# A change to a kernel

A Trainium2 kernel in raw Bass. Each change is traced through the code before it is run; then its result is given, and at the end why.

## The reference

~~~python
import numpy as np
import jax
import jax.numpy as jnp
def _softmax(x, axis=-1):
    return jax.nn.softmax(x, axis=axis)
def _gelu(x):
    return jax.nn.gelu(x, approximate=True)
def _silu(x):
    return jax.nn.silu(x)
def _sigmoid(x):
    return jax.nn.sigmoid(x)
def _layernorm(x, axis=-1, eps=1e-05):
    m = jnp.mean(x, axis=axis, keepdims=True)
    v = jnp.var(x, axis=axis, keepdims=True)
    return (x - m) / jnp.sqrt(v + eps)
def _scatter_add(tgt, idx, src, axis=0):
    return tgt.at[idx].add(src)
def _segment_sum(src, seg, n):
    return jax.ops.segment_sum(src, seg, n)
kernel_name = 'mk_gnn_resnorm_d2_gnn_r8_771559'
def setup_inputs(seed: int=0):
    np.random.seed(seed)
    _w = jnp.asarray
    def _rec_inputs():
        import jax
        import jax.numpy as jnp
        _gk = jax.random.key(seed)
        x = -0.0003713 + 1 * jax.random.normal(jax.random.fold_in(_gk, 1), (12500, 128), jnp.float32)
        _s = jax.random.randint(jax.random.fold_in(_gk, 2), (100000,), 0, 12500, jnp.int32)
        _d = jax.random.randint(jax.random.fold_in(_gk, 3), (100000,), 0, 12500, jnp.int32)
        _loop = jnp.arange(12500, dtype=jnp.int32)
        src = jnp.concatenate([_s, _d, _loop])
        dst = jnp.concatenate([_d, _s, _loop])
        _o = jnp.argsort(dst, stable=True)
        src = src[_o]
        dst = dst[_o]
        edge_type_16 = jax.random.randint(jax.random.fold_in(_gk, 12), (212500,), 0, 16, jnp.int32)
        return (x, src, dst, edge_type_16)
    x, src, dst, edge_type_16 = _rec_inputs()
    def _L0_gnn_setup():
        import jax, jax.numpy as jnp
        import numpy as np
        N_NODES = 12500
        N_EDGES = 400000
        IN_FEAT = 128
        OUT_FEAT = 128
        NUM_RELS = 16
        NUM_BASES = 8
        key = jax.random.key(seed)
        ks = jax.random.split(key, 7)
        x = jax.random.normal(ks[0], (N_NODES, IN_FEAT), dtype=jnp.float32)
        src = jax.random.randint(ks[1], (N_EDGES,), 0, N_NODES, dtype=jnp.int64)
        dst = jax.random.randint(ks[2], (N_EDGES,), 0, N_NODES, dtype=jnp.int64)
        etypes = jax.random.randint(ks[3], (N_EDGES,), 0, NUM_RELS, dtype=jnp.int64)
        gain = float(np.sqrt(2.0))
        limit_w = gain * float(np.sqrt(6.0 / (IN_FEAT + OUT_FEAT)))
        weight = jax.random.uniform(ks[4], (NUM_BASES, IN_FEAT, OUT_FEAT), dtype=jnp.float32, minval=-limit_w, maxval=limit_w)
        limit_c = float(np.sqrt(6.0 / (NUM_RELS + NUM_BASES)))
        w_comp = jax.random.uniform(ks[5], (NUM_RELS, NUM_BASES), dtype=jnp.float32, minval=-limit_c, maxval=limit_c)
        h_bias = jnp.zeros((OUT_FEAT,), dtype=jnp.float32)
        return {'x': x, 'weight': weight, 'w_comp': w_comp, 'h_bias': h_bias, 'src': src, 'dst': dst, 'etypes': etypes}
    _L0_gnn_all = _L0_gnn_setup()
    _L0_gnn_in = {k: v for k, v in _L0_gnn_all.items() if k in ('weight', 'w_comp', 'h_bias')}
    del _L0_gnn_all
    def _L1_gnn_setup():
        import jax, jax.numpy as jnp
        import numpy as np
        N_NODES = 12500
        N_EDGES = 200000
        D_IN = 128
        D_OUT = 128
        key = jax.random.key(seed)
        k1, k2, k3, k4, k5 = jax.random.split(key, 5)
        feat = jax.random.normal(k1, (N_NODES, D_IN), dtype=jnp.float32)
        W_neigh = jax.random.normal(k2, (D_IN, D_OUT), dtype=jnp.float32) * (1.0 / np.sqrt(D_IN))
        W_self = jax.random.normal(k3, (D_IN, D_OUT), dtype=jnp.float32) * (1.0 / np.sqrt(D_IN))
        b_self = jnp.zeros((D_OUT,), dtype=jnp.float32)
        src = jax.random.randint(k4, (N_EDGES,), 0, N_NODES, dtype=jnp.int32)
        dst = jnp.sort(jax.random.randint(k5, (N_EDGES,), 0, N_NODES, dtype=jnp.int32))
        return {'feat': feat, 'W_neigh': W_neigh, 'W_self': W_self, 'b_self': b_self, 'src': src, 'dst': dst}
    _L1_gnn_all = _L1_gnn_setup()
    _L1_gnn_in = {k: v for k, v in _L1_gnn_all.items() if k in ('W_neigh', 'W_self', 'b_self')}
    del _L1_gnn_all
    return {'x': x, 'src': src, 'dst': dst, 'edge_type_16': edge_type_16, 'L0_gnn_weight': _L0_gnn_in['weight'], 'L0_gnn_w_comp': _L0_gnn_in['w_comp'], 'L0_gnn_h_bias': _L0_gnn_in['h_bias'], 'L1_gnn_W_neigh': _L1_gnn_in['W_neigh'], 'L1_gnn_W_self': _L1_gnn_in['W_self'], 'L1_gnn_b_self': _L1_gnn_in['b_self']}
def reference(x, src, dst, edge_type_16, L0_gnn_weight, L0_gnn_w_comp, L0_gnn_h_bias, L1_gnn_W_neigh, L1_gnn_W_self, L1_gnn_b_self):
    import jax
    import jax.numpy as jnp
    def _L0_gnn_ref(x, weight, w_comp, h_bias, src, dst, etypes):
        import jax, jax.numpy as jnp
        import numpy as np
        N_NODES = 12500
        N_EDGES = 400000
        IN_FEAT = 128
        OUT_FEAT = 128
        NUM_RELS = 16
        NUM_BASES = 8
        W = jnp.einsum('rb,bio->rio', w_comp, weight)
        h = jnp.einsum('ni,rio->rno', x, W)
        msg = h[etypes, src]
        node_repr = jax.ops.segment_sum(msg, dst, num_segments=N_NODES)
        node_repr = node_repr + h_bias
        return node_repr
    def _L1_gnn_ref(feat, W_neigh, W_self, b_self, src, dst):
        import jax, jax.numpy as jnp
        import numpy as np
        N_NODES = 12500
        N_EDGES = 200000
        D_IN = 128
        D_OUT = 128
        n = feat.shape[0]
        deg = jax.ops.segment_sum(jnp.ones_like(dst, dtype=feat.dtype), dst, num_segments=n)
        deg = jnp.maximum(deg, 1.0)
        agg = jax.ops.segment_sum(feat[src], dst, num_segments=n)
        h_neigh = agg / deg[:, None] @ W_neigh
        h_self = feat @ W_self + b_self
        return h_self + h_neigh
    x = _layernorm(x + _L0_gnn_ref(x, L0_gnn_weight, L0_gnn_w_comp, L0_gnn_h_bias, src, dst, edge_type_16), axis=-1)
    x = _layernorm(x + _L1_gnn_ref(x, L1_gnn_W_neigh, L1_gnn_W_self, L1_gnn_b_self, src, dst), axis=-1)
    return x
_drawn_inputs = setup_inputs
def setup_inputs(seed=0):
    import zlib
    import numpy as np
    out = dict(_drawn_inputs(seed))
    spreads = {'L0_gnn_h_bias': (0.0, 0.322), 'L1_gnn_b_self': (0.0, 0.1)}
    factors = {}
    for name, (base, spread) in spreads.items():
        noise = np.random.default_rng([zlib.crc32(name.encode()), seed]).standard_normal(out[name].shape)
        drawn = base * np.exp(spread * noise) if base else spread * noise
        out[name] = jnp.asarray(drawn.astype(out[name].dtype))
    for name, factor in factors.items():
        out[name] = (out[name] * factor).astype(out[name].dtype)
    return out
~~~

## The kernel

This version passes the check below. Parts that the changes do not touch are left out, as marked.

~~~python
import concourse.bass as bass
from concourse import mybir
from contextlib import ExitStack
F32 = mybir.dt.float32
I32 = mybir.dt.int32
ALU = mybir.AluOpType
ACT = mybir.ActivationFunctionType
AX = mybir.AxisListType.X
DVE_ONLY = [mybir.EngineType.DVE]
P = 128
WIN = 16
CPG = 8
UNROLL = 8
SLOTS = 8
AHEAD = 4
TPH = 4
QUAD = TPH * P
LAST = 3
LAG = 3
FAR = 65536.0
EPS = 1e-5
def gnn_kernel(nc, x_in, src, dst, etype, weight, w_comp, h_bias, w_neigh, w_self, b_self, x1_rows, out):
    n_nodes, d = x_in.shape
    (n_edges,) = src.shape
    n_bases = weight.shape[0]
    n_rels = w_comp.shape[0]
    assert d == P and n_rels * CPG == P and weight.shape[1] == d and weight.shape[2] == d
    group_edges = CPG * P
    full_chunks = n_edges // P
    rest_edges = n_edges - full_chunks * P
    etiles = -(-n_edges // (P * P))
    chunks = etiles * P
    groups = chunks // CPG
    bodies = groups // UNROLL
    last_tile_chunks = full_chunks - (etiles - 1) * P
    assert 0 < last_tile_chunks < P and rest_edges > 0 and groups % UNROLL == 0
    last_group = groups - 1
    last_group_chunks = full_chunks - last_group * CPG
    assert 0 < last_group_chunks < CPG
    ntiles = -(-n_nodes // P)
    full_ntiles = n_nodes // P
    rest_nodes = n_nodes - full_ntiles * P
    tiles_p = -(-ntiles // UNROLL) * UNROLL
    nodes_p = tiles_p * P
    nbodies = tiles_p // UNROLL
    assert nodes_p >= n_nodes + WIN and rest_nodes > 0 and tiles_p == TPH * bodies
    last_quad = n_nodes // QUAD
    HALF = UNROLL // 2
    ctx = ExitStack()
    with ctx:
        def sb(name, shape, dt=F32):
            return ctx.enter_context(nc.sbuf_tensor(name, shape, dt))
        def pb(name, shape):
            return ctx.enter_context(nc.psum_tensor(name, shape, F32))
        def sem(name):
            return ctx.enter_context(nc.semaphore(name))
        acc = sb("acc", [P, 2, nodes_p])
        xin = sb("xin", [P, 2, TPH, d])
        xout = sb("xout", [P, 2, TPH, d])
# ... lines 60 to 93 left out
        def first_layer(words):
            taken[0] += words
            assert taken[0] <= nodes_p
            return acc[:, 1, taken[0] - words:taken[0]]
        a = first_layer(2 * CPG * n_bases * WIN).rearrange("p (u c b n) -> p u c b n", u=2, c=CPG, b=n_bases)
# ... lines 99 to 149 left out
                self.xt_ready = sem(f"q_xt_ready{n}")
                self.product = sem(f"q_product{n}")
                self.deg = sem(f"q_deg{n}")
                self.rdeg = sem(f"q_rdeg{n}")
                self.added = sem(f"q_added{n}")
                self.bn = sem(f"q_bn{n}")
                self.stats = sem(f"q_stats{n}")
                self.std = sem(f"q_std{n}")
                self.rstd = sem(f"q_rstd{n}")
                self.factors = sem(f"q_factors{n}")
                self.norm = sem(f"q_norm{n}")
                self.zeroed = sem(f"q_zeroed{n}")
                self.stored = sem(f"q_stored{n}")
                self.stored_late = sem(f"q_stored_late{n}")
                self.all = range(self.step_v.num, self.stored_late.num + 1)
        w1 = Sweep("_o1")
        first_in = w1.gathered
        s_first = sem("s_first")
        s_firstf = sem("s_firstf")
        s_firstt = sem("s_firstt")
        s_trr = sem("s_trr")
        s_relc = sem("s_relc")
        s_set = sem("s_set")
        s_pad = sem("s_pad")
        s_ids = sem("s_ids")
        s_w = sem("s_w")
        s_const = sem("s_const")
        s_blk0 = sem("s_blk0")
        s_bias = sem("s_bias")
        s_pl = sem("s_pl")
        s_dl = sem("s_dl")
        s_al = sem("s_al")
        s_srcf = sem("s_srcf")
        s_relf = sem("s_relf")
        s_lo = sem("s_lo")
        s_tr = sem("s_tr")
        s_trc = sem("s_trc")
        s_rowp = sem("s_rowp")
        quads = [(q, min(TPH, etiles - q)) for q in range(0, etiles, TPH)]
        with nc.Block() as block:
            @block.sync
            def _(sp):
                sp.dma_start(src_i[:, 0, :], src[0:P * P].rearrange("(p e) -> p e", e=P)).then_inc(s_first, 16)
                sp.wait_ge(s_pad, 2)
                for dram, tile, t0 in ((dst, dst_i, 0), (src, src_i, 1)):
                    sp.dma_start(tile[:, t0:etiles - 1, :],
                                 dram[t0 * P * P:(etiles - 1) * P * P].rearrange("(t p e) -> p t e", p=P, e=P)).then_inc(s_ids, 16)
                    sp.dma_start(tile[0:last_tile_chunks, etiles - 1, :],
                                 dram[(etiles - 1) * P * P:full_chunks * P].rearrange("(p e) -> p e", e=P)).then_inc(s_ids, 16)
                    sp.dma_start(tile[last_tile_chunks:last_tile_chunks + 1, etiles - 1, 0:rest_edges],
                                 dram[full_chunks * P:n_edges].rearrange("(p e) -> p e", p=1)).then_inc(s_ids, 16)
                    if tile is dst_i:
                        sp.dma_start(bias_col[:, :], h_bias.rearrange("(p o) -> p o", o=1)).then_inc(s_bias, 16)
                sp.dma_start(wb, weight.rearrange("b i o -> i b o")).then_inc(s_w, 16)
                sp.dma_start(wn[:, :], w_neigh).then_inc(s_w, 16)
                sp.dma_start(ws[:, :], w_self).then_inc(s_w, 16)
                sp.dma_start(bself[0:1, :], b_self.rearrange("(p o) -> p o", p=1)).then_inc(s_w, 16)
                sp.wait_ge(s_blk0, 1)
                for c in range(CPG):
                    sp.dma_start(wc_blk[c * n_rels:(c + 1) * n_rels, c, :], w_comp).then_inc(s_w, 16)
            @block.gpsimd
            def _(pool):
                nc.gpsimd.iota(lane_i[:, :], pattern=[[1, WIN]], base=0, channel_multiplier=0).then_inc(s_const, 1)
                nc.gpsimd.iota(part_i[:, :], pattern=[[0, 1]], base=0, channel_multiplier=1).then_inc(s_const, 1)
                nc.gpsimd.iota(due_i[:, :], pattern=[[2 * QUAD, etiles]], base=(1 - LAG) * QUAD,
                               channel_multiplier=0).then_inc(s_const, 1)
                nc.gpsimd.memset(ident[:, :], 0.0).then_inc(s_pl, 1)
                pool.wait_ge(s_pl, 1)
                nc.gpsimd.affine_select(out=ident[:, :], in_=ident[:, :], compare_op=ALU.not_equal, fill=1.0, base=0,
                                        pattern=[[-1, P]], channel_multiplier=1).then_inc(s_const, 1)
                nc.gpsimd.memset(wc_blk[:, :, :], 0.0).then_inc(s_blk0, 1)
                nc.gpsimd.memset(src_t[:, chunks:chunks + SLOTS * CPG], 0).then_inc(s_const, 1)
                pool.wait_ge(w1.idx_ready, 1)
                for s in range(AHEAD):
                    for c in range(CPG):
                        pool.indirect_dma_start(
                            out=rows[:, s, c, :], out_offset=None, in_=x_in,
                            in_offset=bass.IndirectOffsetOnAxis(ap=idx[:, s, c:c + 1], axis=0)).then_inc(first_in[s], 16)
            @block.scalar
            def _(act):
                act.wait_ge(s_first, 16)
                nc.scalar.copy(work3, src_i[:, 0, :]).then_inc(s_firstf, 1)
                act.wait_ge(s_firstt, 1)
                nc.scalar.copy(idx[:, :, :].rearrange("p s c -> p (s c)"), tps[0][:, 0, 0:SLOTS * CPG]).then_inc(w1.idx_ready, SLOTS)
                act.wait_ge(s_ids, 96)
                nc.scalar.copy(work0, src_i).then_inc(s_srcf, 1)
                act.wait_ge(s_bias, 16)
                part = nodes_p // len(quads)
                for k, (q, m) in enumerate(quads):
                    act.wait_ge(s_tr, k + 1)
                    nc.scalar.copy(src_t[:, q * P:(q + m) * P], tps[0][:, 0:m, :]).then_inc(s_trc, 1)
                    nc.scalar.copy(acc[:, 0, k * part:(k + 1) * part], bias_col[:, 0:1].to_broadcast([P, part])).then_inc(s_set, 1)
                act.wait_ge(s_dl, 1)
                nc.scalar.activation(std[:, 0:1], onesm[:, 0:1], ACT.Sqrt).then_inc(s_al, 1)
                act.wait_ge(s_al, 1)
                act.wait_ge(s_set, len(quads))
            @block.vector
            def _(dve):
# ... lines 248 to 272 left out
                dve.wait_ge(s_dl, 9)
                nc.vector.tensor_scalar(lo, lo, float(n_nodes), None, ALU.min).then_inc(s_lo, 1)
                dve.wait_ge(s_lo, 1)
                nc.vector.tensor_tensor(work2, work1, lo.unsqueeze(2).to_broadcast([P, etiles, P]),
# ... lines 277 to 309 left out
            def _(pe):
                pe.wait_ge(s_const, 4)
                pe.wait_ge(s_firstf, 1)
                nc.tensor.transpose(tps[0][:, 0, :], work3, ident[:, :]).then_inc(s_firstt, 1)
                pe.wait_ge(w1.idx_ready, SLOTS)
                pe.wait_ge(s_relf, 1)
                pe.wait_ge(s_srcf, 1)
                for k, (q, m) in enumerate(quads):
                    if k:
                        pe.wait_ge(s_relc, k)
                    for j in range(m):
                        last = nc.tensor.transpose(tps[1][:, j, :], work2[:, q + j, :], ident[:, :])
                    last.then_inc(s_trr, 1)
                    if k == 0:
                        for j in range(m):
                            last = nc.tensor.transpose(tps[0][:, j, :], work0[:, q + j, :], ident[:, :])
                        last.then_inc(s_tr, 1)
                pe.wait_ge(s_lo, 2)
                for k, (q, m) in enumerate(quads):
                    if k >= 2:
                        pe.wait_ge(s_relc, len(quads) + k - 1)
                    for j in range(m):
                        last = nc.tensor.matmul(lbank[k % 2][0:1, j, :], lo[:, q + j:q + j + 1], ident[:, :],
                                                start=True, stop=True)
                    last.then_inc(s_rowp, 1)
                pe.wait_ge(s_relc, 2 * len(quads) - 1)
                nc.tensor.matmul(lbank[0][0:1, 0, :], wide, ident[:, :], start=True, stop=True)
                nc.tensor.matmul(lbank[0][0:1, 1, :], late[:, 0:1], ident[:, :], start=True, stop=True).then_inc(s_rowp, 1)
                for k, (q, m) in enumerate(quads):
                    if k:
                        pe.wait_ge(s_trc, k)
                        for j in range(m):
                            last = nc.tensor.transpose(tps[0][:, j, :], work0[:, q + j, :], ident[:, :])
                        last.then_inc(s_tr, 1)
        nc.all_engine_barrier()
        span_v = nc.values_load(span[0:1, 0:1], min_val=0, max_val=n_nodes - 1,
                                skip_runtime_bounds_check_because="a difference of two node numbers")
        in_order = nc.values_load(span[0:1, 1:2], min_val=0, max_val=1,
                                  skip_runtime_bounds_check_because="a comparison's result")
        def gather_groups(pool, w, table, first=0):
            def body(i, us):
                for u in us:
# ... lines 352 to 357 left out
                    for c in range(real):
                        pool.indirect_dma_start(
                            out=rows[:, s, c, :], out_offset=None, in_=table,
                            in_offset=bass.IndirectOffsetOnAxis(ap=idx[:, s, c:c + 1], axis=0)
                        ).then_inc(w.gathered[s], 16 if c < real - 1 else 16 * (CPG - real + 1))
            body(0, range(first, UNROLL))
            with pool.Fori(1, bodies - 1) as i:
                body(i, range(UNROLL))
            body(bodies - 1, range(UNROLL))
        def gather_in_line(pool, w, table, first=0):
            for g in range(first, groups):
                if g >= SLOTS:
                    pool.wait_ge(w.z_done, g - SLOTS + 1 + 2)
                pool.sem_inc(w.turn, 1)
                real = last_group_chunks + 1 if g == last_group else CPG
                for c in range(real):
                    k = g * CPG + c
                    pool.indirect_dma_start(
                        out=rows[:, g % SLOTS, c, :], out_offset=None, in_=table,
                        in_offset=bass.IndirectOffsetOnAxis(ap=src_t[:, k:k + 1], axis=0)
                    ).then_inc(w.gathered[g % SLOTS], 16 if c < real - 1 else 16 * (CPG - real + 1))
        def forget_gathers(pool, w):
# ... lines 380 to 388 left out
        def rows_in(pe, w, i, u):
            pe.wait_ge(w.gathered[u % SLOTS], (i * (UNROLL // SLOTS) + u // SLOTS + 1) * 16 * CPG)
# ... lines 391 to 394 left out
        def add_group(dve, w, i, u, ready, kinds):
            _, starts = nc.values_load_multi_w_load_instructions(
                base[0:1, bass.ds((i * UNROLL + u) * CPG, CPG)], engines=DVE_ONLY, min_val=0, max_val=n_nodes,
                skip_runtime_bounds_check_because="clamped to the number of nodes, and acc is padded")
            dve.wait_ge(ready, i * UNROLL + u + 1 + 2)
            dve.wait_ge(w.group_added, i * UNROLL + u + 2)
            for c in range(CPG):
                target = acc[:, 0:kinds, bass.ds(starts[c], WIN)]
                if c:
                    dve.wait_ge(w.rmw, i * (UNROLL * (CPG - 1)) + u * (CPG - 1) + c)
                add = nc.vector.tensor_tensor(target, target, yps[u % 2][:, 0:kinds, c, :], ALU.add)
                add.then_inc(w.rmw if c < CPG - 1 else w.group_added, 1)
# ... lines 407 to 411 left out
        def load_relations_by_body(sp, w):
# ... lines 413 to 419 left out
            def last_half():
# ... lines 421 to 425 left out
                sp.wait_ge(w.relations_tail, 16)
                relations(bodies - 1, 1, HALF - 1)
                g0 = last_group * group_edges
                sp.dma_start(erep[0:part, 1, HALF - 1, :],
                             etype[g0:e0].rearrange("(c e) -> c e", e=P).unsqueeze(1)
                             .to_broadcast([last_group_chunks, n_rels, P])).then_inc(w.relations_in[1], 16)
            def load(i):
                first = isinstance(i, int) and i == 0
                last = isinstance(i, int) and i == bodies - 1
                for h in range(2):
                    if not first:
                        sp.wait_ge(w.eoh_ready, i * 2 + h - 1)
                    if last and h:
                        last_half()
                    else:
                        relations(i, h, HALF)
# ... lines 442 to 495 left out
        def plain_sums(pe, w, i, u):
# ... lines 497 to 504 left out
            last.then_inc(w.z_done, 1)
        def load_rows(sp, n, k, table):
            sp.wait_ge(n.added, k + 1)
            sp.dma_start(xin[:, 0], table[bass.ds(k * QUAD, QUAD), :].rearrange("(t p) f -> p t f", p=P)
                         ).then_inc(n.loaded, 16)
        def load_late_rows(sp, n, table):
            k = last_quad - 1
            sp.dma_start(xin[:, 1], table[k * QUAD:(k + 1) * QUAD, :].rearrange("(t p) f -> p t f", p=P)
                         ).then_inc(n.loaded_late, 16)
        def load_last_rows(sp, n, table, after):
            sp.wait_ge(n.added, after + 2)
            sp.dma_start(xin[:, 0, 0, :], table[last_quad * QUAD:full_ntiles * P, :]).then_inc(n.loaded, 16)
            sp.dma_start(xin[0:rest_nodes, 0, 1, :], table[full_ntiles * P:n_nodes, :]).then_inc(n.loaded, 16)
        def stage_sums(act, n, k, m=TPH):
            act.wait_ge(n.product, k + 1)
            nc.scalar.copy(stage[:, 0:m], acc[:, 0, bass.ds(k * QUAD, m * P)]).then_inc(n.staged, 1)
# ... lines 521 to 530 left out
        def turn_sums(pe, n, k, m=TPH):
            pe.wait_ge(n.added, k + 1)
            pe.wait_ge(n.staged, k + 1)
            for j in range(m):
                last = nc.tensor.transpose(tps[1][:, j, :], stage[:, j, :], ident[:, :])
            last.then_inc(n.product, 1)
        def turn_x1(pe, n, k, loaded, count, s=0, m=TPH):
            pe.wait_ge(n.xt_ready, k + 1)
            pe.wait_ge(loaded, count)
            for j in range(m):
                last = nc.tensor.transpose(tps[0][:, j, :], xin[:, s, j, :], ident[:, :])
            last.then_inc(n.turned, 1)
        def copy_x1t(act, n, k, m=TPH):
            act.wait_ge(n.product, k + 1)
            act.wait_ge(n.turned, k + 1)
            nc.scalar.copy(xt[:, 0:m, :], tps[0][:, 0:m, :]).then_inc(n.xt_ready, 1)
# ... lines 547 to 555 left out
        def free_rows_out(dve, n, k):
            dve.wait_ge(n.stored, (k + 1) * 16)
        def add_rows(dve, n, k, loaded, count, s=0, m=TPH):
            dve.wait_ge(n.product, k + 2)
            dve.wait_ge(loaded, count)
            nc.vector.tensor_tensor(xout[:, s, 0:m], xin[:, s, 0:m], tps[1][:, 0:m, :], ALU.add).then_inc(n.added, 1)
        def tile_stats(dve, n, k, s=0, m=TPH):
            dve.wait_ge(n.added, k + 2)
            dve.sem_inc(n.step_v, 1)
            for j in range(m):
                last = nc.vector.bn_stats(stats[:, 0, j, :], xout[:, s, j, :])
            last.then_inc(n.bn, 1)
            dve.wait_ge(n.bn, k + 1)
            dve.sem_inc(n.step_v, 1)
            for j in range(m):
                last = nc.vector.bn_aggr(mv[:, j, :], stats[:, 0, j, :])
            last.then_inc(n.stats, 1)
        def roots(act, n, k):
            act.wait_ge(n.stats, k + 1)
            nc.scalar.activation(std[:, :], mv[:, :, 1], ACT.Sqrt, bias=epst[:, 0:1], scale=1.0).then_inc(n.std, 1)
        def tile_factors(dve, n, k):
            dve.wait_ge(n.norm, k + 1)
            dve.wait_ge(n.std, k + 1)
            nc.vector.reciprocal(rstd[:, :], std[:, :]).then_inc(n.rstd, 1)
            dve.wait_ge(n.rstd, k + 1)
            nc.vector.scalar_tensor_tensor(out=shift[:, :], in0=mv[:, :, 0], scalar=-1.0, in1=rstd[:, :],
                                           op0=ALU.mult, op1=ALU.mult).then_inc(n.factors, 1)
        def normalise(act, n, k, s=0, m=TPH):
            act.wait_ge(n.factors, k + 1)
            act.sem_inc(n.step_a, 1)
            for j in range(m):
                last = nc.scalar.activation(xout[:, s, j, :], xout[:, s, j, :], ACT.Identity, bias=shift[:, j:j + 1],
                                            scale=rstd[:, j:j + 1])
            last.then_inc(n.norm, 1)
        def store_rows(sp, n, k, table):
            sp.wait_ge(n.norm, k + 2)
            sp.dma_start(table[bass.ds(k * QUAD, QUAD), :].rearrange("(t p) f -> p t f", p=P),
                         xout[:, 0]).then_inc(n.stored, 16)
        def store_late_rows(sp, n, table):
            k = last_quad - 1
            sp.wait_ge(n.norm, k + 2)
            sp.dma_start(table[k * QUAD:(k + 1) * QUAD, :].rearrange("(t p) f -> p t f", p=P),
                         xout[:, 1]).then_inc(n.stored_late, 16)
        def store_last_rows(sp, n, table):
            sp.wait_ge(n.norm, last_quad + 2)
            sp.dma_start(table[last_quad * QUAD:full_ntiles * P, :], xout[:, 0, 0, :]).then_inc(n.stored_late, 16)
            sp.dma_start(table[full_ntiles * P:n_nodes, :], xout[0:rest_nodes, 0, 1, :]).then_inc(n.stored_late, 16)
        assert full_ntiles == last_quad * TPH + 1
        w2 = Sweep("_o2")
        n1, n2 = Norm("_o1"), Norm("_o2")
        with nc.If(in_order):
            degrees_zero = sem("degrees_zero")
            last_tiles = ntiles - last_quad * TPH
            late_quad = last_quad - 1
            assert bodies - LAG == late_quad
            with nc.Block() as block:
                @block.sync
                def _(sp):
                    load = load_relations_by_body(sp, w1)
                    for i in range(LAG + 1):
                        load(i)
                    load_rows(sp, n1, 0, x_in)
                    load_late_rows(sp, n1, x_in)
                    for i in range(LAG + 1, bodies - 1):
                        load(i)
                        load_rows(sp, n1, i - LAG, x_in)
                        store_rows(sp, n1, i - LAG - 1, x1_rows)
                    load(bodies - 1)
                    load_rows(sp, n1, late_quad - 1, x_in)
                    store_rows(sp, n1, late_quad - 2, x1_rows)
                    load_last_rows(sp, n1, x_in, late_quad - 1)
                    store_rows(sp, n1, late_quad - 1, x1_rows)
                    store_late_rows(sp, n1, x1_rows)
                    store_last_rows(sp, n1, x1_rows)
                    sp.wait_ge(n1.stored, (late_quad + 1) * 16)
                    sp.wait_ge(n1.stored_late, 48)
                    load_rows(sp, n2, 0, x1_rows)
                    load_late_rows(sp, n2, x1_rows)
                    for k in range(0, late_quad - 1):
                        load_rows(sp, n2, k + 1, x1_rows)
                        store_rows(sp, n2, k, out)
                    load_last_rows(sp, n2, x1_rows, late_quad - 1)
                    store_rows(sp, n2, late_quad - 1, out)
                    store_late_rows(sp, n2, out)
                    store_last_rows(sp, n2, out)
                    sp.wait_ge(n2.stored, (late_quad + 1) * 16)
                    sp.wait_ge(n2.stored_late, 48)
                @block.gpsimd
                def _(pool):
                    gather_in_line(pool, w1, x_in, first=AHEAD)
                    pool.wait_ge(n1.stored, (late_quad + 1) * 16)
                    pool.wait_ge(n1.stored_late, 48)
                    pool.sem_inc(w1.turn, 1)
                    gather_in_line(pool, w2, x1_rows[0:n_nodes, :])
                @block.scalar
                def _(act):
                    act.sem_inc(w1.z_copied, 2)
                    act.sem_inc(n1.norm, 1)
                    def layer1(i, quads_too, end=False):
                        k = i - LAG
                        for u in range(UNROLL):
                            if u == UNROLL - LAST + 1 and end:
                                roots(act, n1, late_quad)
                            copy_sums(act, w1, i, u, False)
                            if u == UNROLL - LAST + 1 and end:
                                normalise(act, n1, late_quad, 1)
                            if not quads_too:
                                continue
                            if u == 0:
                                act.wait_ge(w1.group_added, i * UNROLL + 2)
                                stage_sums(act, n1, k)
                            if u == 3:
                                roots(act, n1, k)
                            if u == 5:
                                normalise(act, n1, k)
                            if u == UNROLL - LAST and end:
                                act.wait_ge(w1.group_added, groups - LAST + 2)
                                stage_sums(act, n1, late_quad)
                    for i in range(0, LAG):
                        layer1(i, False)
                    for i in range(LAG, bodies - 1):
                        layer1(i, True)
                    layer1(bodies - 1, True, end=True)
                    act.wait_ge(w1.group_added, groups + 2)
                    stage_sums(act, n1, last_quad, last_tiles)
                    roots(act, n1, last_quad)
                    normalise(act, n1, last_quad, 0, last_tiles)
                    act.sem_inc(n2.xt_ready, 1)
                    act.sem_inc(n2.norm, 1)
                    act.wait_ge(n1.norm, last_quad + 2)
                    act.sem_inc(n1.start, 1)
                    def layer2(i, quads_too, end=False):
                        k = i - LAG
                        for u in range(UNROLL):
                            if u == 1 and quads_too:
                                copy_x1t(act, n2, k)
                            if u == 5 and quads_too:
                                roots(act, n2, k)
                            if u == 6 and quads_too:
                                normalise(act, n2, k)
                            if u == UNROLL - LAST and end:
                                copy_x1t(act, n2, late_quad)
                            if u == UNROLL - 1 and end:
                                roots(act, n2, late_quad)
                    for i in range(0, LAG):
                        layer2(i, False)
                    for i in range(LAG, bodies - 1):
                        layer2(i, True)
                    layer2(bodies - 1, True, end=True)
                    normalise(act, n2, late_quad, 1)
                    copy_x1t(act, n2, last_quad, last_tiles)
                    roots(act, n2, last_quad)
                    normalise(act, n2, last_quad, 0, last_tiles)
                @block.vector
                def _(dve):
                    dve.sem_inc(w1.a_ready, 1)
                    dve.sem_inc(w1.group_added, 2)
                    dve.sem_inc(n1.added, 1)
                    dve.sem_inc(n1.stored, 16)
                    def zero_quad(k):
                        nc.vector.tensor_copy(acc[:, 0, bass.ds(k * QUAD, QUAD)],
                                              zero[:, 0:1].to_broadcast([P, QUAD])).then_inc(n1.zeroed, 1)
                    def layer1(i, quads_too, end=False):
                        k = i - LAG
                        for u in range(UNROLL):
                            scale_onehot(dve, w1, i, u)
                            if u == UNROLL - LAST + 2 and end:
                                tile_factors(dve, n1, late_quad)
                            if u:
                                add_group(dve, w1, i, u - 1, w1.y_done, 1)
                            if u == 2 and quads_too:
                                free_rows_out(dve, n1, k)
                                add_rows(dve, n1, k, n1.loaded, (k + 1) * 16)
                                zero_quad(k)
                                tile_stats(dve, n1, k)
                            if u == 4 and quads_too:
                                tile_factors(dve, n1, k)
                            if u == UNROLL - LAST + 1 and end:
                                add_rows(dve, n1, late_quad, n1.loaded_late, 16, 1)
                                zero_quad(late_quad)
                                tile_stats(dve, n1, late_quad, 1)
                        add_group(dve, w1, i, UNROLL - 1, w1.y_done, 1)
                    dve.sem_inc(n1.start, 1)
                    for i in range(0, LAG):
                        layer1(i, False)
                    for i in range(LAG, bodies - 1):
                        layer1(i, True)
                    layer1(bodies - 1, True, end=True)
                    dve.wait_ge(n1.stored, (late_quad + 1) * 16)
                    add_rows(dve, n1, last_quad, n1.loaded, (late_quad + 2) * 16, 0, last_tiles)
                    tile_stats(dve, n1, last_quad, 0, last_tiles)
                    tile_factors(dve, n1, last_quad)
                    zero_quad(last_quad)
                    nc.vector.memset(acc[:, 1, :], 0.0).then_inc(degrees_zero, 1)
                    dve.wait_ge(degrees_zero, 1)
                    dve.wait_ge(n1.norm, last_quad + 2)
                    dve.sem_inc(w2.group_added, 2)
                    dve.sem_inc(n2.added, 1)
                    dve.sem_inc(n2.stored, 16)
                    def layer2(i, quads_too, end=False):
                        k = i - LAG
                        for u in range(UNROLL):
                            plain_onehot(dve, w2, i, u)
                            if u:
                                add_group(dve, w2, i, u - 1, w2.z_done, 2)
                            if u == 1 and quads_too:
                                stage_means(dve, n2, k)
                            if u == 4 and quads_too:
                                free_rows_out(dve, n2, k)
                                add_rows(dve, n2, k, n2.loaded, (k + 1) * 16)
                                tile_stats(dve, n2, k)
                            if u == 6 and quads_too:
                                tile_factors(dve, n2, k)
                            if u == UNROLL - LAST and end:
                                dve.wait_ge(w2.group_added, groups - LAST + 2)
                                stage_means(dve, n2, late_quad)
                            if u == UNROLL - 1 and end:
                                add_rows(dve, n2, late_quad, n2.loaded_late, 16, 1)
                                tile_stats(dve, n2, late_quad, 1)
                        add_group(dve, w2, i, UNROLL - 1, w2.z_done, 2)
                    for i in range(0, LAG):
                        layer2(i, False)
                    for i in range(LAG, bodies - 1):
                        layer2(i, True)
                    layer2(bodies - 1, True, end=True)
                    tile_factors(dve, n2, late_quad)
                    dve.wait_ge(w2.group_added, groups + 2)
                    stage_means(dve, n2, last_quad, last_tiles)
                    dve.wait_ge(n2.stored, (late_quad + 1) * 16)
                    add_rows(dve, n2, last_quad, n2.loaded, (late_quad + 2) * 16, 0, last_tiles)
                    tile_stats(dve, n2, last_quad, 0, last_tiles)
                    tile_factors(dve, n2, last_quad)
                @block.tensor
                def _(pe):
                    pe.sem_inc(w1.wc_ready, 2)
                    pe.sem_inc(w1.z_done, 2)
                    pe.sem_inc(w1.y_done, 2)
                    pe.sem_inc(n1.product, 1)
                    def layer1(i, quads_too, end=False):
                        for u in range(UNROLL):
                            basis_sums(pe, w1, i, u)
                            project(pe, w1, i, u)
                            if u == 1 and quads_too:
                                turn_sums(pe, n1, i - LAG)
                            if u == UNROLL - LAST and end:
                                turn_sums(pe, n1, late_quad)
                    for i in range(0, LAG):
                        layer1(i, False)
                    for i in range(LAG, bodies - 1):
                        layer1(i, True)
                    layer1(bodies - 1, True, end=True)
                    turn_sums(pe, n1, last_quad, last_tiles)
                    pe.wait_ge(n1.added, last_quad + 2)
                    pe.sem_inc(w2.z_done, 2)
                    pe.sem_inc(n2.product, 1)
                    def layer2(i, quads_too, end=False):
                        k = i - LAG
                        for u in range(UNROLL):
                            plain_sums(pe, w2, i, u)
                            if u == 0 and quads_too:
                                turn_x1(pe, n2, k, n2.loaded, (k + 1) * 16)
                            if u == 3 and quads_too:
                                both_products(pe, n2, k)
                            if u == UNROLL - LAST and end:
                                turn_x1(pe, n2, late_quad, n2.loaded_late, 16, 1)
                            if u == UNROLL - LAST + 1 and end:
                                both_products(pe, n2, late_quad)
                    for i in range(0, LAG):
                        layer2(i, False)
                    for i in range(LAG, bodies - 1):
                        layer2(i, True)
                    layer2(bodies - 1, True, end=True)
                    turn_x1(pe, n2, last_quad, n2.loaded, (late_quad + 2) * 16, 0, last_tiles)
                    both_products(pe, n2, last_quad, last_tiles)
        with nc.Else():
            w, n = w2, n1
            base_kept = sem("base_kept")
            last_tiles = ntiles - last_quad * TPH
            with nc.Block() as block:
                @block.gpsimd
                def _(pool):
                    for s in range(AHEAD):
                        pool.wait_ge(first_in[s], 16 * CPG)
                @block.vector
                def _(dve):
                    nc.vector.tensor_copy(base0[0:1, :], base[0:1, :]).then_inc(base_kept, 1)
                    dve.wait_ge(base_kept, 1)
            nc.all_engine_barrier()
            with nc.Fori(0, span_v + 1, WIN):
                with nc.Block() as block:
                    @block.sync
                    def _(sp):
                        load = load_relations_by_body(sp, w)
                        load(0)
                        with sp.Fori(1, bodies - 1) as i:
                            load(i)
                        load(bodies - 1)
                    @block.gpsimd
                    def _(pool):
                        gather_groups(pool, w, x_in)
                        forget_gathers(pool, w)
                    @block.scalar
                    def _(act):
                        act.sem_inc(w.z_copied, 2)
                        stage_first_indices(w)
                        with act.Fori(0, bodies) as i:
                            for u in range(UNROLL):
                                copy_sums(act, w, i, u)
                    @block.vector
                    def _(dve):
                        dve.sem_inc(w.a_ready, 1)
                        dve.sem_inc(w.group_added, 2)
                        with dve.Fori(0, bodies) as i:
                            for u in range(UNROLL):
                                scale_onehot(dve, w, i, u)
                                if u:
                                    add_group(dve, w, i, u - 1, w.y_done, 1)
                            add_group(dve, w, i, UNROLL - 1, w.y_done, 1)
                        dve.wait_ge(w.group_added, groups + 2)
                        next_sweep(dve, w)
                    @block.tensor
                    def _(pe):
                        pe.sem_inc(w.wc_ready, 2)
                        pe.sem_inc(w.z_done, 2)
                        pe.sem_inc(w.y_done, 2)
                        with pe.Fori(0, bodies) as i:
                            for u in range(UNROLL):
                                basis_sums(pe, w, i, u)
                                project(pe, w, i, u)
                nc.all_engine_barrier(sems_to_clear=w.all)
            with nc.Block() as block:
                @block.scalar
                def _(act):
                    act.sem_inc(n.norm, 1)
                    with act.Fori(0, last_quad) as k:
                        stage_sums(act, n, k)
                        roots(act, n, k)
                        normalise(act, n, k)
                    stage_sums(act, n, last_quad, last_tiles)
                    roots(act, n, last_quad)
                    normalise(act, n, last_quad, 0, last_tiles)
                @block.tensor
                def _(pe):
                    pe.sem_inc(n.product, 1)
                    with pe.Fori(0, last_quad) as k:
                        turn_sums(pe, n, k)
                    turn_sums(pe, n, last_quad, last_tiles)
                @block.vector
                def _(dve):
                    dve.sem_inc(n.added, 1)
                    dve.sem_inc(n.stored, 16)
                    nc.vector.tensor_copy(base[0:1, :], base0[0:1, :]).then_inc(n.start, 1)
                    nc.vector.tensor_copy(lane[:, :], lane_i[:, :])
                    with dve.Fori(0, last_quad) as k:
                        free_rows_out(dve, n, k)
                        add_rows(dve, n, k, n.loaded, (k + 1) * 16)
                        tile_stats(dve, n, k)
                        tile_factors(dve, n, k)
                    dve.wait_ge(n.stored, (last_quad + 1) * 16)
                    add_rows(dve, n, last_quad, n.loaded, (last_quad + 2) * 16, 0, last_tiles)
                    tile_stats(dve, n, last_quad, 0, last_tiles)
                    tile_factors(dve, n, last_quad)
                @block.gpsimd
                def _(pool):
                    pool.wait_ge(n.start, 1)
                    def zero_both(k):
                        pool.wait_ge(n.product, k + 2)
                        pool.sem_inc(n.step_p, 1)
                        nc.gpsimd.tensor_copy(acc[:, :, bass.ds(k * QUAD, QUAD)],
                                              zero[:, 0:1].unsqueeze(2).to_broadcast([P, 2, QUAD]))
                    with pool.Fori(0, last_quad) as k:
                        zero_both(k)
                    zero_both(last_quad)
                @block.sync
                def _(sp):
                    with sp.Fori(0, last_quad) as k:
                        load_rows(sp, n, k, x_in)
                        store_rows(sp, n, k, x1_rows)
                    load_last_rows(sp, n, x_in, last_quad - 1)
                    store_last_rows(sp, n, x1_rows)
                    sp.wait_ge(n.stored, (last_quad + 1) * 16)
                    sp.wait_ge(n.stored_late, 32)
            nc.all_engine_barrier(sems_to_clear=n.all)
            with nc.Fori(0, span_v + 1, WIN):
                with nc.Block() as block:
                    @block.gpsimd
                    def _(pool):
                        gather_groups(pool, w, x1_rows[0:n_nodes, :])
                        forget_gathers(pool, w)
                    @block.scalar
                    def _(act):
                        stage_first_indices(w)
                        with act.Fori(0, bodies) as i:
                            for u in range(UNROLL):
                                free_slot(act, w, i, u)
                    @block.vector
                    def _(dve):
                        dve.sem_inc(w.group_added, 2)
                        with dve.Fori(0, bodies) as i:
                            for u in range(UNROLL):
                                plain_onehot(dve, w, i, u)
                                if u:
                                    add_group(dve, w, i, u - 1, w.z_done, 2)
                            add_group(dve, w, i, UNROLL - 1, w.z_done, 2)
                        dve.wait_ge(w.group_added, groups + 2)
                        next_sweep(dve, w)
                    @block.tensor
                    def _(pe):
                        pe.sem_inc(w.z_done, 2)
                        with pe.Fori(0, bodies) as i:
                            for u in range(UNROLL):
                                plain_sums(pe, w, i, u)
                nc.all_engine_barrier(sems_to_clear=w.all)
            with nc.Block() as block:
                @block.scalar
                def _(act):
                    act.sem_inc(n.norm, 1)
                    act.sem_inc(n.xt_ready, 1)
                    with act.Fori(0, last_quad) as k:
                        copy_x1t(act, n, k)
                        roots(act, n, k)
                        normalise(act, n, k)
                    copy_x1t(act, n, last_quad, last_tiles)
                    roots(act, n, last_quad)
                    normalise(act, n, last_quad, 0, last_tiles)
                @block.tensor
                def _(pe):
                    pe.sem_inc(n.product, 1)
                    with pe.Fori(0, last_quad) as k:
                        turn_x1(pe, n, k, n.loaded, (k + 1) * 16)
                        both_products(pe, n, k)
                    turn_x1(pe, n, last_quad, n.loaded, (last_quad + 2) * 16, 0, last_tiles)
                    both_products(pe, n, last_quad, last_tiles)
                @block.vector
                def _(dve):
                    dve.sem_inc(n.added, 1)
                    dve.sem_inc(n.stored, 16)
                    with dve.Fori(0, last_quad) as k:
                        stage_means(dve, n, k)
                        free_rows_out(dve, n, k)
                        add_rows(dve, n, k, n.loaded, (k + 1) * 16)
                        tile_stats(dve, n, k)
                        tile_factors(dve, n, k)
                    stage_means(dve, n, last_quad, last_tiles)
                    dve.wait_ge(n.stored, (last_quad + 1) * 16)
                    add_rows(dve, n, last_quad, n.loaded, (last_quad + 2) * 16, 0, last_tiles)
                    tile_stats(dve, n, last_quad, 0, last_tiles)
                    tile_factors(dve, n, last_quad)
                @block.sync
                def _(sp):
                    with sp.Fori(0, last_quad) as k:
                        load_rows(sp, n, k, x1_rows)
                        store_rows(sp, n, k, out)
                    load_last_rows(sp, n, x1_rows, last_quad - 1)
                    store_last_rows(sp, n, out)
                    sp.wait_ge(n.stored, (last_quad + 1) * 16)
                    sp.wait_ge(n.stored_late, 32)
_INS = ["x", "src", "dst", "edge_type_16", "L0_gnn_weight", "L0_gnn_w_comp", "L0_gnn_h_bias", "L1_gnn_W_neigh",
        "L1_gnn_W_self", "L1_gnn_b_self"]
def kernel(**inputs):
# ... lines 1016 to 1021 left out
    for name in _INS:
        a = _np.ascontiguousarray(inputs[name])
        arrays[f"in_{name}_dram"] = a
        args.append(nc.dram_tensor(f"in_{name}_dram", a.shape, _mybir.dt.from_np(a.dtype), kind="ExternalInput").ap())
    n_nodes, d = inputs["x"].shape
    step = P * UNROLL
    x1_rows = nc.dram_tensor("x1_rows", (-(-n_nodes // step) * step, d), F32, kind="Internal").ap()
    out = nc.dram_tensor("out_dram", (n_nodes, d), F32, kind="ExternalOutput").ap()
# ... lines 1030 to 1033 left out
~~~

## The check

Each version is built for the chip and then run in the instruction-level simulator with its race detector on. The run must end, and the outputs must be finite and agree with the reference within bounds. A version can fail by a data race, a semaphore race, a deadlock, NaN or inf, wrong values, a read of memory that it has not written, or a refusal by the build. The simulator fills memory that was never written with NaN and refuses most reads of bytes that still belong to an earlier tile.

## Change 1, to the kernel above

~~~diff
--- before.py
+++ after.py
@@ -162,6 +162,8 @@
                 self.stored = sem(f"q_stored{n}")
                 self.stored_late = sem(f"q_stored_late{n}")
                 self.all = range(self.step_v.num, self.stored_late.num + 1)
+        T = nc.dram_tensor("t_rows", (2 * nodes_p, d), F32, kind="Internal").ap()
+        t_in = sem("t_in")
         w1 = Sweep("_o1")
         first_in = w1.gathered
         s_first = sem("s_first")
@@ -190,6 +192,7 @@
             @block.sync
             def _(sp):
                 sp.dma_start(src_i[:, 0, :], src[0:P * P].rearrange("(p e) -> p e", e=P)).then_inc(s_first, 16)
+                sp.dma_start(T[0:n_nodes, :], x_in).then_inc(t_in, 16)
                 sp.wait_ge(s_pad, 2)
                 for dram, tile, t0 in ((dst, dst_i, 0), (src, src_i, 1)):
                     sp.dma_start(tile[:, t0:etiles - 1, :],
@@ -603,6 +606,7 @@
         assert full_ntiles == last_quad * TPH + 1
         w2 = Sweep("_o2")
         n1, n2 = Norm("_o1"), Norm("_o2")
+        x1t = T[nodes_p:2 * nodes_p, :]
         with nc.If(in_order):
             degrees_zero = sem("degrees_zero")
             last_tiles = ntiles - last_quad * TPH
@@ -619,22 +623,22 @@
                     for i in range(LAG + 1, bodies - 1):
                         load(i)
                         load_rows(sp, n1, i - LAG, x_in)
-                        store_rows(sp, n1, i - LAG - 1, x1_rows)
+                        store_rows(sp, n1, i - LAG - 1, x1t)
                     load(bodies - 1)
                     load_rows(sp, n1, late_quad - 1, x_in)
-                    store_rows(sp, n1, late_quad - 2, x1_rows)
+                    store_rows(sp, n1, late_quad - 2, x1t)
                     load_last_rows(sp, n1, x_in, late_quad - 1)
-                    store_rows(sp, n1, late_quad - 1, x1_rows)
-                    store_late_rows(sp, n1, x1_rows)
-                    store_last_rows(sp, n1, x1_rows)
+                    store_rows(sp, n1, late_quad - 1, x1t)
+                    store_late_rows(sp, n1, x1t)
+                    store_last_rows(sp, n1, x1t)
                     sp.wait_ge(n1.stored, (late_quad + 1) * 16)
                     sp.wait_ge(n1.stored_late, 48)
-                    load_rows(sp, n2, 0, x1_rows)
-                    load_late_rows(sp, n2, x1_rows)
+                    load_rows(sp, n2, 0, x1t)
+                    load_late_rows(sp, n2, x1t)
                     for k in range(0, late_quad - 1):
-                        load_rows(sp, n2, k + 1, x1_rows)
+                        load_rows(sp, n2, k + 1, x1t)
                         store_rows(sp, n2, k, out)
-                    load_last_rows(sp, n2, x1_rows, late_quad - 1)
+                    load_last_rows(sp, n2, x1t, late_quad - 1)
                     store_rows(sp, n2, late_quad - 1, out)
                     store_late_rows(sp, n2, out)
                     store_last_rows(sp, n2, out)
@@ -642,11 +646,12 @@
                     sp.wait_ge(n2.stored_late, 48)
                 @block.gpsimd
                 def _(pool):
-                    gather_in_line(pool, w1, x_in, first=AHEAD)
+                    pool.wait_ge(t_in, 16)
+                    gather_in_line(pool, w1, T, first=AHEAD)
                     pool.wait_ge(n1.stored, (late_quad + 1) * 16)
                     pool.wait_ge(n1.stored_late, 48)
                     pool.sem_inc(w1.turn, 1)
-                    gather_in_line(pool, w2, x1_rows[0:n_nodes, :])
+                    gather_in_line(pool, w2, T)
                 @block.scalar
                 def _(act):
                     act.sem_inc(w1.z_copied, 2)
~~~

### Trace

1. The diff, hunk by hunk.
   - Hunk 1 adds DRAM tensor `T` of `(2 * nodes_p, d)` and semaphore `t_in`, before `w1 = Sweep("_o1")`.
   - Hunk 2 adds `sp.dma_start(T[0:n_nodes, :], x_in).then_inc(t_in, 16)` after the first src load.
   - Hunk 3 adds `x1t = T[nodes_p:2 * nodes_p, :]`.
   - Hunk 4, in-order branch: all layer 1 stores and layer 2 row loads move from `x1_rows` to `x1t`.
   - Hunk 5: Pool waits for `t_in`, then gathers layer 1 from `T` (was `x_in`) and layer 2 from `T` (was `x1_rows[0:n_nodes, :]`). The index operand is untouched.

2. Sizes. n_nodes = 12500 and n_edges = 212500. `ntiles` = 98, `full_ntiles` = 97, `rest_nodes` = 84, `tiles_p` = 104, `nodes_p` = 13312. `etiles` = 13, `chunks` = 1664, `groups` = 208, `bodies` = 26, `last_quad` = 24, `late_quad` = 23. The assertions hold: 104 = 4 * 26, 97 = 24 * 4 + 1, and 26 - 3 = 23. `T` has 26624 rows: rows 0..12499 take x, and `x1t` covers rows 13312..26623. `T` takes no SBUF.

3. Is the copy legal and complete before use? It is a contiguous fp32 DRAM-to-DRAM copy on the SP queue with no cast. The Trainium skill's page "DMA: Bandwidth & Descriptors" permits 65,535 descriptors per engine. Even if the copy carried an outer dim of 12500, so that k were 10 (12500 / 10 = 1250), at one descriptor per row each engine would get about 1251. The same page says that the full 16 means all data has landed. `t_in` has one increment of 16, and Pool has `pool.wait_ge(t_in, 16)` before the first gather from `T`. Closed by that wait.

4. Does the new semaphore disturb a range? `self.all = range(self.step_v.num, self.stored_late.num + 1)` spans consecutive allocations inside an object. `t_in` is allocated before `w1`, between no two members. Only one instruction increments it and no printed clear covers it. The total semaphore count cannot be formed from the printed lines; the growth is one.

5. The first gathers. The setup block still gathers groups 0..3 with `in_=x_in` into slots 0..3. The in-line gather starts at `first=AHEAD`, which is 4. The values in `T[0:12500]` equal x, so mixing the tables in layer 1 is harmless.

6. Layer 1 through `gather_in_line`. At g = 4 there is no z wait, and it reads `T` at `src_t[:, 32:33]`. At g = 100 it waits for `z_done` >= 95 and fills slot 4 from chunks 800..807. At g = 207, `real` = 4 + 1 = 5 and the last increment is 16 * 4 = 64, giving 4 * 16 + 64 = 128 = 16 * CPG. Each index is a source node in 0..12499, or 0 in the tail set by the `memset(src_t[:, chunks:...], 0)`. The fill of the partial chunk is in omitted lines. In range, the rows come from the written x part.

7. Do layer 1 gathers collide with layer 1 stores, now in one tensor? `store_rows(sp, n1, k, x1t)` writes rows 13312 + 512k onward. At k = 0 that is 13312..13823; the last rows end at 13312 + 12499 = 25811. The gathers touch rows up to 12499. The bytes are disjoint. A detector that took an indirect read as its whole table would see an overlap, but nothing printed says that it does. This stays a possibility only.

8. Do the moved dense accesses agree? Stores 0..22 go through `store_rows`, with the initial 16 from `dve.sem_inc(n1.stored, 16)`, so `stored` reaches 24 * 16 = (late_quad + 1) * 16. The late quad and two last pieces give 48 on `stored_late`. SP waits for both before `load_rows(sp, n2, 0, x1t)`. These loads read 13312 + k * 512, exactly where the stores wrote. `load_late_rows` reads quad 23, `load_last_rows` rows 24 * 512 = 12288..12415 and 12416..12499 of `x1t`. All were written under the same view. Closed by SP's two waits.

9. Does Pool read x1 in layer 2? It waits for the same two counts, so x1 has landed at rows 13312..25811. It then runs `gather_in_line(pool, w2, T)`. Inside, the source is `in_=table` with `IndirectOffsetOnAxis(ap=src_t[:, k:k + 1], axis=0)`. An index s selects row s of `T`, counted from row 0, because the table operand is `T` itself and not the `x1t` view.

10. Could the index have been raised by `nodes_p` in between? `src_t` is filled in the setup by `nc.scalar.copy(src_t[:, q * P:(q + m) * P], tps[0][:, 0:m, :])` from the transposed src numbers. The same columns k serve w1 and w2. The in-order branch's printed lines contain no write to `src_t`, and the diff adds none. The omitted helpers `plain_onehot` and `plain_sums` are unchanged; for the original layer 2 on `x1_rows[0:n_nodes, :]` the indices had to be unshifted. An upward shift by 13312 there would have gone past that 12500-row table.

11. Trips by hand for w2. At g = 0, c = 0, a source node 5 reads `T[5]` = x[5], while x1[5] lies at row 13317. At g = 100 and g = 207 it is the same: each row lies in 0..12499. No trip reaches 13312. Those rows were written in setup, so they are finite and initialised, and layer 2 only reads them.

12. Effect. The reference takes `agg = segment_sum(feat[src], dst)` with feat = x1, the normalised sum of x and the relation layer. The kernel aggregates raw x instead. The relation message sums weigh heavily in x1: 8 bases with weights up to about 0.31 over 128 features and about 17 edges per node. So x1[s] and x[s] are very different vectors. The mean through `W_neigh` is wrong for every node; the self term, from `x1t`, is right. The final layernorm does not remove such an error.

13. Is this branch taken? dst is argsorted in `setup_inputs`, so `in_order` is meant to be 1. The Else branch still uses `x_in` and `x1_rows`, unchanged; its span and order tests lie in omitted lines.

14. Hang or NaN? Pool's extra wait is met by an SP DMA that depends on nothing. All other counts are as before, and the gathered values are finite normals. Neither appears.

15. Weighing. The copy, its wait, the relocated stores and the loads are sound. The certain fault, on every schedule, is the layer 2 gather from the base of `T` with unshifted indices: it fetches x in place of x1. A conservative race report on the shared tensor (step 7), or one about its unwritten gap rows, is possible but rests on nothing printed. The forecast is finite but wrong outputs.

Verdict before the run: it gives wrong values (chance of passing: 3 in 100).

### Result

The version gave wrong values.

~~~text
output 0 (12500, 128): relative error 2.281e-01 (under 2e-2 is asked for); farthest at (10052, 18): -0.8624855875968933 for 0.8022962212562561
~~~

## Trying a fix

Steps 9 to 12 found this: output 0 is finite, but its relative error is 2.281e-01 against 2e-2, with -0.8624855875968933 for 0.8022962212562561 at (10052, 18). Layer 2 must add nodes_p to src_t once, after every layer 1 gather, so the one table T stays for both layers.

~~~diff
--- before.py
+++ after.py
@@ -652,4 +652,5 @@
                     pool.wait_ge(n1.stored_late, 48)
                     pool.sem_inc(w1.turn, 1)
+                    pool.wait_ge(degrees_zero, 2)
                     gather_in_line(pool, w2, T)
                 @block.scalar
@@ -754,4 +755,6 @@
                     nc.vector.memset(acc[:, 1, :], 0.0).then_inc(degrees_zero, 1)
                     dve.wait_ge(degrees_zero, 1)
+                    nc.vector.tensor_scalar(src_t[:, 0:chunks], src_t[:, 0:chunks], float(nodes_p), None,
+                                            ALU.add).then_inc(degrees_zero, 1)
                     dve.wait_ge(n1.norm, last_quad + 2)
                     dve.sem_inc(w2.group_added, 2)
~~~

Indices become 13312 to 25811, exact in fp32 and inside T, so layer 2 fetches x1. The Vector engine has by then waited for group 207's y_done, which follows the layer 1 gathers, and Pool waits for the second increment of degrees_zero. That increment is issued after the wait for the first. The remaining risks are src_t's dtype, likely int32, in tensor_scalar, and a left-out reader of src_t. Both look small. Chance of passing: 85 in 100.

The patched version passed the check.

The run passed, which confirms that raised indices read x1 in layer 2 and that `src_t` takes the addition; the patched version was not run on a chip. The patch cures the fault and keeps `T` for both layers. That the addition comes after the last layer 1 gather has read its indices rests partly on left-out lines: the `y_done` increment and the Tensor engine's use of `rows_in` are not printed. "Layer 2 must add nodes_p to src_t" holds while `T` itself is passed as the table; passing `x1t[0:n_nodes, :]` might be another place to mend, but no printed gather takes a table that starts past row 0, and this was not run. Pool's layer 2 gathers give up their possible overlap with the clearing of `acc[:, 1, :]`.

## Why change 1 failed

The rule that decides is the code's own: with `in_=table`, an index counts rows of the operand passed as the table, so an offset carried by another view of the same tensor does not reach it. Before the change, `x1_rows[0:n_nodes, :]` protected these lines, since its row 0 held node 0 and plain node numbers fitted. A chip would be harmed too: the same indices would fetch the same wrong rows (not run).

The trace in hindsight. The forecast was right. Steps 9 to 11 decided it, and they hold.

Two side statements are false. Step 6 has indices "or 0 in the tail set by the" memset: that memset covers columns 1664..1727, while the last group reads columns 1656..1660. Step 12 has "weights up to about 0.31": the limit is sqrt(2) * sqrt(6 / 256), about 0.22. Neither bears on the finding.

Step 7's doubt about a table-wide overlap and step 15's about unwritten gap rows are settled for this check: the run ended with wrong values, not a race or read report, and the patched version passed with the same tensor shared by both layers. Step 13 rested on omitted span and order lines, and step 10 partly on unseen helpers.

To carry over. When two tables are merged into one tensor and dense accesses go through an offset view, check each indirect gather meant to read that view's rows as well: while the merged tensor itself is passed as the table, its indices must carry the same row offset.
